# A change to a kernel

A Trainium2 kernel in raw Bass. Each change is traced through the code before it is run; then its result is given, and at the end why.

## The inputs

From the reference program:

~~~python
kernel_name = 'mk_decoder_postln_d1_seqx_r4_7557f7'
~~~

The reference program's inputs, by name, type and shape:

~~~text
x: float32 [16, 128, 1024]
ctx_4096: float32 [16, 128, 1024]
L0_attn_w_q: float32 [1024, 1024]
L0_attn_w_k: float32 [1024, 1024]
L0_attn_w_v: float32 [1024, 1024]
L0_attn_w_out: float32 [1024, 1024]
L0_xattn_weight: float32 [128, 128, 3]
L0_ffn_w_gate: float32 [2752, 1024]
L0_ffn_w_up: float32 [2752, 1024]
L0_ffn_w_down: float32 [1024, 2752]
~~~

## The kernel

This version passes the check below. Parts that the changes do not touch are left out, as marked.

~~~python
from contextlib import ExitStack
import numpy as np
import concourse.bass as bass
from concourse import mybir
P = 128
B, S, D = 16, 128, 1024
H, HD = 16, 64
KT = D // P
I = 2752
IT = -(-I // P)
HALF = 512
WCH = 16
CW = D * I // WCH // P
WPB = 8
PASS = 3 * WCH // WPB
PITCH = 1032
MAGIC = 12582912.0
FIT = 2.0 ** 14
FOLD = 2.0 ** -21
EPS_LN, EPS_Q, EPS_COS = 1e-5, 1e-5, 1e-8
ALU = mybir.AluOpType
ACT = mybir.ActivationFunctionType
F32 = mybir.dt.float32
BF16 = mybir.dt.bfloat16
F16 = mybir.dt.float16
# ... lines 26 to 28 left out
AX_X = mybir.AxisListType.X
RADD = bass.bass_isa.ReduceOp.add
RMAX = bass.bass_isa.ReduceOp.max
CHUNKS = [(c * HALF, min(HALF, I - c * HALF)) for c in range(-(-I // HALF))]
HT_USES = ((0, 6), (6, 12), (12, 17), (17, 22))
HQ_NEEDS = [-(-min(hi * P, I) * 4 // I) for _, hi in HT_USES]
def apart(eng):
    eng.nop(nofuse=True)
class Steps:
    def __init__(self, eng, sem):
        self.eng, self.sem, self.start, self.turn, self.n = eng, sem, 0, 0, 0
    def done(self, ins):
        ins.then_inc(self.sem, 1)
        self.n += 1
        return self.n
    def wait(self, n):
        self.eng.wait_ge(self.sem, self.start + self.turn + n)
    def loop(self, turn, per):
        self.start, self.turn, self.n, self.per = self.start + self.n, turn * per, 0, per
    def end_loop(self, turns, name):
        if self.n != self.per:
            raise ValueError(f"{name}: {self.n} steps in a turn, {self.per} said")
        self.start, self.turn, self.n = self.start + turns * self.per, 0, 0
DVE_TURN = {"sum": 17, "cut": 27, "plain": 17}
POOL_TURN = {"sum": 10, "cut": 10, "plain": 10}
DVE_TURN2 = 23
def decoder(nc, x, ctx, wqT, wkT, wvT, woT, w_ffn, conv_w, cos, sin, causal, ident, select, out):
    x1_dram = nc.dram_tensor("x1_scratch", (B, S, D), F32, kind="Internal").ap()
    sim_dram = nc.dram_tensor("sim_scratch", (B, 3, 3, PITCH), BF16, kind="Internal").ap()
    tern_dram = nc.dram_tensor("ternary_scratch", (3 * WCH, P, CW), U8, kind="Internal").ap()
    with ExitStack() as stack:
        def sb(name, shape, dt):
            return stack.enter_context(nc.sbuf_tensor(name, shape, dt))
        def sem(name):
            return stack.enter_context(nc.semaphore(name))
        ps = stack.enter_context(nc.psum_tensor("ps", [P, 8, HALF], F32))
# ... lines 65 to 67 left out
        expo = sb("expo", [P, 2, 9], F32)
        wsc = sb("wsc", [P, 3], F32)
        magic = sb("magic", [P, 1], F32)
        weights = sb("weights", [P, 4 * KT + 2, D], F32)
        w_parts = weights[:, 0:4 * KT].rearrange("p j n -> p (j n)").bitcast(F16) \
            .rearrange("p (m k a n) -> p m k a n", m=4, k=KT, a=2)
        prob, probT = (weights[:, 4 * KT + j].rearrange("p (a t n) -> p a t n", a=2, t=4) for j in range(2))
        wqkv = weights[:, 0:3 * KT].rearrange("p j n -> p (j n)")
        w8 = wqkv.bitcast(FP8)
        gate8 = w8[:, 0:KT * I].rearrange("p (k n) -> p k n", k=KT)
        up8 = w8[:, KT * I:2 * KT * I].rearrange("p (k n) -> p k n", k=KT)
        down8 = w8[:, 2 * KT * I:2 * KT * I + IT * D].rearrange("p (k n) -> p k n", k=IT)
        over_qkv = [(2 * KT * I + IT * D) // 4]
        over_out = [3 * KT * D]
        def over(area, words):
            area[0] += words
            return weights[:].rearrange("p j n -> p (j n)")[:, area[0] - words:area[0]]
# ... lines 85 to 98 left out
        def hquarter(a, buf=hbuf):
            return buf[:, a * (I // 4):(a + 1) * (I // 4)]
        wsq = sb("wsq", [P, 4, KT], F32)
        wnorm = sb("wnorm", [P, 4, 4], F32)
# ... lines 103 to 115 left out
        v = sb("v", [P, D], F32)
        qkT = sb("qkT", [P, 2, 4, P], F32)
        negmax = sb("negmax", [P, 2, 4], F32)
        rowsum = sb("rowsum", [P, H], F32)
        rinv = sb("rinv", [P, H], F32)
        o = sb("o", [P, D], F32)
        oT = sb("oT", [P, 2, KT, P], F16)
        xres = sb("xres", [P, D], F32)
        stats = sb("stats", [P, 2, 6], F32)
        mv = sb("mv", [P, 2], F32)
        rstd = sb("rstd", [P, 2], F32)
        ctx9 = sb("ctx9", [P, 9, P], F32)
        sq = sb("sq", [P, 9, P], F32)
        nsq = sb("nsq", [P, 9], F32)
# ... lines 130 to 156 left out
        w_scale = sem("w_scale")
        w_high = sem("w_high")
        w_split = sem("w_split")
# ... lines 160 to 166 left out
        xres_loaded = sem("xres_loaded")
        x1_stored = sem("x1_stored")
# ... lines 169 to 221 left out
        def tr_pair(b, j):
            return 91 + j if isinstance(b, int) and b == B - 1 else b * 6 + (2 + j)
        def pj_uses(n, j):
            return j // 2 if isinstance(n, int) and n == 0 else n * 4 + (j // 2 - 1)
        def pj_out(b):
            return 4 * B - 1 if isinstance(b, int) and b == B - 1 else b * 4 + 6
        def o_parts(b):
            return 2 * B if isinstance(b, int) and b == B - 1 else b * 2 + 3
        PJ, TR, SC, OB = 0, 2, 4, 6
        TH, AC = 4, 6
        def turns(eng, body, steps=None, between=None, per=None):
            for mode, lo, hi in (("sum", 0, PASS), ("cut", PASS, 2 * PASS), ("plain", 2 * PASS, B - 2)):
                if between is not None and mode == "cut":
                    between()
                if mode != "plain":
                    body(lo, mode, True, True)
                    lo += 1
                with eng.Fori(lo, hi) as b:
                    if steps is not None:
                        steps.loop(b - lo, per[mode])
                    body(b, mode, True, True)
                if steps is not None:
                    steps.end_loop(hi - lo, mode)
            body(B - 2, "plain", True, False)
            body(B - 1, "plain", False, False)
        block = stack.enter_context(nc.Block())
        @block.sync
        def _(sp):
# ... lines 250 to 264 left out
            def load_x1(n):
                sp.dma_start(x1p[:, 1:D + 1], x1_dram[bass.ds(n, 1)].rearrange("o s d -> s (o d)")).then_inc(x1_loaded, 16)
                sp.dma_start(sims, sim_dram[bass.ds(n, 1), :, :, 0:D].rearrange("o q r t -> (o q r) t")).then_inc(sims_loaded, 16)
            def turn(b, mode, has_next, has_next2):
                def w_load(c):
                    sp.wait_ge(wch_free[c % 2], b * (WPB // 2) + c // 2)
                    idx = b * WPB + c if mode == "sum" else (b - PASS) * WPB + c
                    sp.dma_start(wch[:, c % 2], w_ffn[bass.ds(idx, 1)].rearrange("o p n -> p (o n)")) \
                        .then_inc(wch_loaded[c % 2], 16)
                def w_store(c):
                    u = b - PASS
                    sp.wait_ge(wch_free[c % 2], b * (WPB // 2) + c // 2 + 1)
                    apart(sp)
                    sp.dma_start(tern_dram[bass.ds(u * WPB + c, 1)].rearrange("o p n -> p (o n)"), tern[:, c % 2].bitcast(U8)) \
                        .then_inc(tern_stored[c % 2], 16)
# ... lines 280 to 282 left out
                if has_next2:
                    sp.wait_ge(parts_ready, b * 2 + 2)
                    sp.dma_start(x_in[:], x[bass.ds(b + 2, 1)].rearrange("o s d -> s (o d)")).then_inc(x_loaded, 16)
                sp.wait_ge(ctx_squared, b)
                sp.wait_ge(ctx_mult, b)
                row = ctx[bass.ds(b, 1)].rearrange("o (p j) c -> p (o j) c", j=8)
                sp.dma_start(ctx9[:, 0:8], row).then_inc(ctx_loaded, 16)
                sp.dma_start(ctx9[0:P - 1, 8:9], row[1:P, 0:1]).then_inc(ctx_loaded, 16)
                sp.wait_ge(x1_stored, b * 16)
                sp.dma_start(xres[:], x[bass.ds(b, 1)].rearrange("o s d -> s (o d)")).then_inc(xres_loaded, 16)
                if not has_next:
                    for m, w8m in enumerate((gate8, up8)):
                        src = tern_dram[m * WCH:(m + 1) * WCH].rearrange("r p n -> (r p n)").rearrange("(k p n) -> p k n", p=P, n=I)
                        for t in (0, 4):
                            sp.dma_start(w8m[:, t:t + 4].bitcast(U8), src[:, t:t + 4]).then_inc(ffn_in, 16)
                    src = tern_dram[2 * WCH:3 * WCH].rearrange("r p n -> (r p n)").rearrange("(i n) -> i n", n=D)
# ... lines 299 to 312 left out
                        if mode == "cut":
                            w_store(c - 2)
                        w_load(c)
                    if mode == "cut":
                        w_store(WPB - 2)
                        w_store(WPB - 1)
                if not has_next:
                    sp.wait_ge(pair_free[0], 1)
                    load_x1(1)
                sp.wait_ge(sims_ready, b + 1)
                for j, row in ((0, 1), (1, 2), (1, 0)):
                    off = 1 if row == 0 else 0
                    dst = sim_dram[bass.ds(b, 1), :, row, off:off + D].rearrange("o q (p t) -> p (o q) t", t=8)
                    sp.dma_start(dst, simp[:, :, j]).then_inc(sims_stored, 16)
                sp.wait_ge(x1_ready, b + 1)
                sp.dma_start(x1_dram[bass.ds(b, 1)].rearrange("o s d -> s (o d)"), xres[:]).then_inc(x1_stored, 16)
            turns(sp, turn)
            sp.wait_ge(x1_stored, 16 * B)
            sp.wait_ge(sims_stored, 16 * 3 * (B + 1))
            def turn2(i, load):
                if load:
                    sp.wait_ge(pair_free[0], i * 4 + 5)
                    load_x1(i + 2)
                sp.wait_ge(out_ready, i + 1)
                sp.dma_start(out[bass.ds(i, 1)].rearrange("o s d -> s (o d)"), y[:]).then_inc(out_stored, 16)
            turn2(0, True)
            with sp.Fori(1, B - 2) as i:
# ... lines 340 to 344 left out
        def _(pe):
            def transposes(pair, tiles, first_wait=None):
                for w in range(2):
                    pe.wait_ge(tr_free[w], pair)
                    for t in range(4):
                        ins = nc.tensor.transpose(ps[:, TR + w, t * P:(t + 1) * P], tiles[4 * w + t], idf[:])
                    ins.then_inc(tr_full[w], 1)
            def parts_T(pair, cut):
                pe.wait_ge(parts_ready, cut)
                for w in range(2):
                    pe.wait_ge(tr_free[w], pair)
                    bank = ps[:, TR + w].bitcast(F16)
                    for t in range(KT):
                        ins = nc.tensor.transpose(bank[:, t * P:(t + 1) * P], parts[:, w, t * P:(t + 1) * P], idh[:])
                    ins.then_inc(tr_full[w], 1)
            def product(bank, partsT, weights, half):
                for t in range(KT):
                    for a, w in ((0, 0), (0, 1), (1, 0)):
                        ins = nc.tensor.matmul(ps[:, bank], partsT[:, a, t], weights[:, t, w, half * HALF:(half + 1) * HALF],
                                               start=(t == 0 and a + w == 0), stop=(t == KT - 1 and a == 1))
                return ins
            def qkv(n, j):
                m, half = ((0, 0), (1, 0), (0, 1), (1, 1), (2, 0), (2, 1))[j]
                if j == 0:
                    for w in range(2):
                        pe.wait_ge(tr_free[w], n * 6 - 4)
                pe.wait_ge(pj_free[j % 2], pj_uses(n, j))
                product(PJ + j % 2, xT, w_parts[:, m], half).then_inc(pj_full[j % 2], 1)
            def spread(n, kk, bank=TH):
                if kk == 0:
# ... lines 375 to 393 left out
            def xq_T(n, uses):
                pe.wait_ge(xq_ready, n + 1)
                if not (isinstance(uses, int) and uses == 0):
                    pe.wait_ge(pair_free[1], uses)
                bank = ps[:, 2].bitcast(BF16)
                for t in range(KT):
                    ins = nc.tensor.transpose(bank[:, t * P:(t + 1) * P], xq[:, t * P:(t + 1) * P], idb[:])
                ins.then_inc(pair_full[1], 1)
            def first_qkv(m):
# ... lines 403 to 406 left out
                for t in range(KT):
                    pe.wait_ge(w_split, KT * m + t + 1)
                    for half in range(2):
                        for a, w in ((0, 0), (0, 1), (1, 0)):
# ... lines 411 to 414 left out
            def turn(b, mode, has_next, has_next2):
                def proj(j):
                    if has_next:
                        qkv(b + 1, j)
                def qk_T(u):
                    pe.wait_ge(roped, 4 if isinstance(b, int) and b == 0 else b * 4 + (2 * u + 2))
                    transposes(tr_pair(b, u), [s[:, (4 * u + t) * P:(4 * u + t + 1) * P] for s in (q, k) for t in range(4)])
# ... lines 422 to 430 left out
                def prob_T(u):
                    pe.wait_ge(prob_ready, b * 2 + (u + 1))
                    transposes(tr_pair(b, 2 + u), [prob[:, r, t] for r in range(2) for t in range(4)])
# ... lines 434 to 445 left out
                def spread0(kk):
                    if not has_next:
                        if kk == 0:
                            pe.wait_ge(set_up2, 3)
                            for c in range(2):
                                pe.wait_ge(pj_free[c], pj_out(b))
                        spread(0, kk, PJ)
# ... lines 453 to 475 left out
                if isinstance(b, int) and b == 0:
                    pe.wait_ge(w_split, KT * 4)
                if not has_next:
                    pe.wait_ge(pair_free[0], 1)
                for c in range(2):
                    pe.wait_ge(pj_free[c], pj_out(b))
                    product(PJ + c, oT, w_parts[:, 3], c).then_inc(pj_full[c], 1)
                    if c == 0 and has_next2:
                        parts_T(tr_pair(b, 5), b * 2 + 4)
# ... lines 485 to 492 left out
            def turn2(i, has_next):
# ... lines 494 to 521 left out
                for t in range(IT):
                    if t in (0, 12):
                        for w in range(2):
                            pe.wait_ge(trh_free[w], i * 2 + (1 if t == 0 else 2))
                        apart(pe)
                    if t == 19 and has_next:
# ... lines 528 to 540 left out
        def _(act):
            def copy_bank1(pair, dst):
                act.wait_ge(tr_full[1], pair + 1)
                nc.scalar.copy(dst, ps[:, TR + 1].rearrange("p (t n) -> p t n", t=4)).then_inc(tr_free[1], 1)
            def low_out(pair, dst):
                act.wait_ge(tr_full[1], pair + 1)
                nc.scalar.copy(dst, ps[:, TR + 1].bitcast(F16).rearrange("p (t n) -> p t n", n=P)).then_inc(tr_free[1], 1)
            def high_x(n, cuts):
                act.wait_ge(x_scale, n + 1)
                act.wait_ge(tr_full[1], cuts)
                nc.scalar.mul(parts[:, 0], x_in[:], xfit[:, 4:5]).then_inc(parts_high, 1)
            def v_chunk(n, c):
                act.wait_ge(pj_full[c], pj_uses(n, 4 + c) + 1)
                act.wait_ge(pv_full, n * 2)
                nc.scalar.mul(v[:, c * HALF:(c + 1) * HALF], ps[:, PJ + c], FOLD).then_inc(pj_free[c], 1)
            def round_x(n):
                act.wait_ge(xs_ready, n + 1)
                nc.scalar.activation(xrnd, x2n, ACT.Identity, scale=xscale[:, 0:1], bias=magic[:, 0:1]) \
                    .then_inc(x_rounded, 1)
            def turn(b, mode, has_next, has_next2):
                def abs_chunk(c):
                    if mode == "sum":
                        act.wait_ge(wch_loaded[c % 2], b * (16 * WPB // 2) + 16 * (c // 2 + 1))
                        nc.scalar.activation(wch[:, c % 2], wch[:, c % 2], ACT.Abs,
                                             accum_out=abs_part[:, bass.ds(b * WPB + c, 1)]).then_inc(wch_free[c % 2], 1)
                def exps(u):
                    for r in range(2):
                        act.wait_ge(max_ready, b * 4 + (2 * u + r + 1))
                        for t in range(4):
                            h = 8 * u + 2 * t + r
                            ins = nc.scalar.activation(prob[:, r, t], prob[:, r, t], ACT.Exp, scale=undo[:, 0, 0:1],
                                                       bias=negmax[:, r, t:t + 1], accum_out=rowsum[:, h:h + 1])
                    ins.then_inc(prob_ready, 1)
                copy_bank1(tr_pair(b, 0), qkT[:, 1])
                act.wait_ge(scores_full, b * 2 + 1)
                copy_bank1(tr_pair(b, 1), qkT[:, 1])
                exps(0)
                act.wait_ge(ctx_loaded, b * 32 + 32)
                act.wait_ge(dots_ready, b)
                nc.scalar.square(sq[:], ctx9[:]).then_inc(ctx_squared, 1)
                abs_chunk(0)
                abs_chunk(1)
                act.wait_ge(pv_full, b * 2)
                copy_bank1(tr_pair(b, 2), probT[:, 1])
                exps(1)
                abs_chunk(2)
                abs_chunk(3)
                act.wait_ge(pv_full, b * 2 + 1)
                copy_bank1(tr_pair(b, 3), probT[:, 1])
                if not has_next:
                    round_x(0)
                abs_chunk(4)
                abs_chunk(5)
                act.wait_ge(o_ready, b * 2 + 2)
                act.wait_ge(tr_full[1], b * 6 + 2 if not isinstance(b, int) else min(6 * b + 2, 6 * B - 5))
                nc.scalar.copy(parts[:, 0], o[:]).then_inc(parts_high, 1)
                if has_next:
                    v_chunk(b + 1, 0)
                low_out(tr_pair(b, 4), oT[:, 1])
                if has_next2:
                    high_x(b + 2, tr_pair(b, 4) + 1)
                if has_next:
                    v_chunk(b + 1, 1)
                abs_chunk(6)
                abs_chunk(7)
                if has_next2:
                    low_out(tr_pair(b, 5), xT[:, 1])
            def square(n):
                m, t = n // KT, n % KT
                act.wait_ge(w_in[m][t // 2], 16)
                if n:
                    act.wait_ge(w_squared, n)
                nc.scalar.activation(sq[:, 0:8].rearrange("p a n -> p (a n)"), weights[:, n + 2], ACT.Square,
                                     accum_out=wsq[:, m, t:t + 1]).then_inc(w_squared, 1)
            def high_w(n):
                m, t = n // KT, n % KT
                act.wait_ge(w_scale, m + 1)
                if n >= 2:
                    act.wait_ge(w_split, n - 1)
                nc.scalar.mul(w_parts[:, m, t, 0], weights[:, n + 2], wnorm[:, m, 2:3]).then_inc(w_high, 1)
            act.wait_ge(x_scale, 1)
            nc.scalar.mul(parts[:, 0], x_in[:], xfit[:, 4:5]).then_inc(parts_high, 1)
            for n in range(KT):
                square(n)
            low_out(0, xT[:, 1])
            for n in range(KT, KT + 2):
                square(n)
            for n in range(4 * KT):
                if n % 4:
                    high_w(n)
                if n + KT + 2 < 4 * KT:
                    square(n + KT + 2)
                if n == 3 * KT - 2:
                    high_x(1, 1)
                if n == 3 * KT + 2:
# ... lines 636 to 639 left out
            def turn2(i, has_next):
                for c, (at, n) in enumerate(CHUNKS):
                    w = c % 2
                    act.wait_ge(pair_full[w], i * 4 + (2 + c // 2))
                    nc.scalar.activation(silu[:, w, 0:n], ps[:, 2 * w, 0:n], ACT.Silu, scale=xscale[:, 1:2]) \
                        .then_inc(silu_ready, 1)
                act.wait_ge(hs_ready, i + 1)
                for a in (0, 2):
                    nc.scalar.activation(hquarter(a), hquarter(a), ACT.Identity,
# ... lines 649 to 656 left out
        def _(dve):
            st = Steps(dve, dve_steps)
            def copy_bank0(pair, dst):
                dve.wait_ge(tr_full[0], pair + 1)
                nc.vector.tensor_copy(dst, ps[:, TR].rearrange("p (t n) -> p t n", t=4)).then_inc(tr_free[0], 1)
            def rope(n, j):
                dve.wait_ge(pj_full[j % 2], pj_uses(n, j) + 1)
                dve.wait_ge(roped, n * 4 + j)
                src = ps[:, PJ + j % 2]
                nc.vector.scalar_tensor_tensor(out=rope_c[:].rearrange("p (h d) -> p h d", d=HD),
                                               in0=src.rearrange("p (h d) -> p h d", d=HD), scalar=FOLD,
                                               in1=cosb[:].unsqueeze(1).broadcast_to([P, 8, HD]), op0=ALU.mult, op1=ALU.mult)
                src = src.rearrange("p (h i e) -> p e h i", i=HD // 2, e=2)
                dst = rope_s[:].rearrange("p (h i e) -> p e h i", i=HD // 2, e=2)
                for e in range(2):
                    ins = nc.vector.scalar_tensor_tensor(out=dst[:, e], in0=src[:, 1 - e], scalar=FOLD,
                                                         in1=sinb[:, e].unsqueeze(1).broadcast_to([P, 8, HD // 2]),
                                                         op0=ALU.mult, op1=ALU.mult)
                ins.then_inc(pj_free[j % 2], 1)
            def high_out(pair, dst):
                dve.wait_ge(tr_full[0], pair + 1)
                nc.vector.tensor_copy(dst, ps[:, TR].bitcast(F16).rearrange("p (t n) -> p t n", n=P)).then_inc(tr_free[0], 1)
            def power(dst, src):
                return nc.vector.tensor_scalar(dst.bitcast(U32), src.bitcast(U32), 0x7F800000, None, ALU.bitwise_and)
            def x_maximum(n):
                dve.wait_ge(x_loaded, n * 16 + 16)
                if not (isinstance(n, int) and n == 0):
                    dve.wait_ge(x_max_all, n)
                nc.vector.tensor_reduce(xfit[:, 0:1], x_in[:], AX_X, ALU.max, apply_absolute_value=True).then_inc(x_max, 1)
            def x_factors(n):
                dve.wait_ge(x_max_all, n + 1)
                s = st.done(nc.vector.tensor_scalar(xfit[:, 1:2], xfit[:, 6:7], 1e-30, None, ALU.max))
                st.wait(s)
                s = st.done(power(xfit[:, 2:3], xfit[:, 1:2]))
                st.wait(s)
                s = st.done(nc.vector.reciprocal(xfit[:, 3:4], xfit[:, 2:3]))
                st.wait(s)
                nc.vector.tensor_scalar(xfit[:, 4:5], xfit[:, 3:4], FIT, None, ALU.mult).then_inc(x_scale, 1)
                s = st.done(nc.vector.tensor_scalar(xfit[:, 5:6], xfit[:, 2:3], 1.0 / FIT / FOLD, None, ALU.mult))
                st.wait(s)
            def x_undo(slot):
                st.done(nc.vector.scalar_tensor_tensor(out=undo[:, slot, 0:1], in0=xfit[:, 5:6], scalar=xfit[:, 5:6],
                                                       in1=wboth[:, 0:1], op0=ALU.mult, op1=ALU.mult))
                s = st.done(nc.vector.tensor_scalar(undo[:, slot, 1:2], xfit[:, 5:6], wboth[:, 1:2], None, ALU.mult))
                st.wait(s)
            def low_x(n, cut):
                dve.wait_ge(parts_high, cut)
                nc.vector.scalar_tensor_tensor(out=parts[:, 1], in0=x_in[:], scalar=xfit[:, 4:5], in1=parts[:, 0],
                                               op0=ALU.mult, op1=ALU.subtract).then_inc(parts_ready, 1)
            def thresholds():
                dve.wait_ge(wch_free[1], PASS * WPB // 2)
# ... lines 708 to 715 left out
            def scale_steps(src):
                s = st.done(nc.vector.tensor_reduce(amax[:, 0:1], src, AX_X, ALU.max, apply_absolute_value=True))
                st.wait(s)
                s = st.done(nc.vector.tensor_scalar(amax[:, 1:2], amax[:, 0:1], EPS_Q, None, ALU.max))
                st.wait(s)
                st.done(nc.vector.tensor_scalar(amax[:, 3:4], amax[:, 1:2], 1.0 / 127.0, None, ALU.mult))
                s = st.done(nc.vector.reciprocal(amax[:, 2:3], amax[:, 1:2]))
                st.wait(s)
            def norm_sums(buf):
                for c in range(2):
                    s = st.done(nc.vector.bn_stats(stats2[:, c], buf[:, c * HALF:(c + 1) * HALF]))
                st.wait(s)
                apart(dve)
                s = st.done(nc.vector.bn_aggr(mv2[:], stats2[:].rearrange("p a b -> p (a b)")))
                st.wait(s)
                nc.vector.tensor_scalar(rstd2[:, 0:1], mv2[:, 1:2], EPS_LN, None, ALU.add).then_inc(var2_ready, 1)
            def norm_out(buf, n):
                dve.wait_ge(rstd2_ready, n)
                return nc.vector.tensor_scalar(buf, buf, mv2[:, 0:1], rstd2[:, 1:2], ALU.subtract, ALU.mult)
            def weigh(n, kk, bank=TH):
                if kk == 0:
                    dve.wait_ge(x1_loaded, n * 16 + 16)
                dve.wait_ge(spread_full, n * 3 + (kk + 1))
                nc.vector.tensor_tensor(prodG[:, kk], ps[:, bank:bank + 2].rearrange("p a n -> p (a n)"),
                                        x1p[:, kk:kk + D], ALU.mult).then_inc(weighed, 1)
            def residual(n, uses):
                dve.wait_ge(pair_full[0], uses + 1)
                if not (isinstance(n, int) and n == 0):
                    dve.wait_ge(x2_copied, n)
                nc.vector.tensor_tensor(x2n, ps[:, 0:2].rearrange("p a n -> p (a n)"), x1p[:, 1:D + 1], ALU.add) \
                    .then_inc(pair_free[0], 1)
                dve.wait_ge(pair_free[0], uses + 1)
            def scale_x(norms):
                st.wait(st.done(norm_out(x2n, norms)))
                scale_steps(x2n)
                nc.vector.tensor_scalar(xscale[:, 0:1], amax[:, 2:3], 127.0, None, ALU.mult)
                nc.vector.tensor_scalar(xscale[:, 1:3], wsc[:, 0:2], amax[:, 3:4], None, ALU.mult).then_inc(xs_ready, 1)
            def integers_x(n):
                dve.wait_ge(x_rounded, n + 1)
                nc.vector.tensor_scalar(xq, xrnd, MAGIC, 127.0, ALU.subtract, ALU.min).then_inc(xq_ready, 1)
            def xqT_out(uses):
                dve.wait_ge(pair_full[1], uses + 1)
                nc.vector.tensor_scalar(xqT, ps[:, 2].bitcast(BF16).rearrange("p (t n) -> p t n", n=P), -128.0, None,
                                        ALU.max).then_inc(pair_free[1], 1)
            def turn(b, mode, has_next, has_next2):
                def cut_chunk(c):
                    if mode == "cut":
                        u = b - PASS
                        if c == 0:
                            s = st.done(nc.vector.tensor_copy(thr[:, 0:1], thr_all[:, bass.ds(u, 1)]))
                            st.wait(s)
                            s = st.done(nc.vector.tensor_scalar(thr[:, 1:2], thr[:, 0:1], -1.0, None, ALU.mult))
                            st.wait(s)
                        dve.wait_ge(wch_free[(c + 1) % 2], b * (WPB // 2) + (c + 1) // 2)
                        dve.wait_ge(wch_loaded[c % 2], b * (16 * WPB // 2) + 16 * (c // 2 + 1))
                        apart(dve)
                        s = st.done(nc.vector.tensor_scalar(below[:], wch[:, c % 2], thr[:, 1:2], None, ALU.is_lt, saturate=False))
                        st.wait(s)
                        dve.wait_ge(tern_stored[c % 2], u * (16 * WPB // 2) + 16 * (c // 2))
                        apart(dve)
                        nc.vector.scalar_tensor_tensor(out=tern[:, c % 2], in0=wch[:, c % 2], scalar=thr[:, 0:1], in1=below[:],
                                                       op0=ALU.is_gt, op1=ALU.subtract, saturate=False).then_inc(wch_free[c % 2], 1)
                def mask_max(u):
                    dve.wait_ge(scores_full, b * 2 + (u + 1))
                    dve.wait_ge(tr_full[1], b * 6 if u == 0 else tr_pair(b, 2) + 1)
                    for r in range(2):
                        n = b * 4 + (2 * u + r + 1)
                        nc.vector.tensor_tensor(prob[:, r], ps[:, SC + r].rearrange("p (t n) -> p t n", t=4),
                                                maskb[:].unsqueeze(1).broadcast_to([P, 4, P]), ALU.min).then_inc(scores_free, 1)
                        dve.wait_ge(scores_free, n)
                        s = st.done(nc.vector.tensor_reduce(negmax[:, r], prob[:, r], AX_X, ALU.max))
                        st.wait(s)
                        nc.vector.tensor_scalar(negmax[:, r], negmax[:, r], undo[:, 0, 0:1], -1.0, ALU.mult, ALU.mult) \
                            .then_inc(max_ready, 1)
                def normalise(u):
                    dve.wait_ge(pv_full, b * 2 + (u + 1))
                    s = st.done(nc.vector.reciprocal(rinv[:, 8 * u:8 * u + 8], rowsum[:, 8 * u:8 * u + 8]))
                    st.wait(s)
                    if u == 0:
                        dve.wait_ge(tr_full[1], b * 6 + 1)
                    nc.vector.tensor_tensor(o[:, u * HALF:(u + 1) * HALF].rearrange("p (h d) -> p h d", d=HD),
                                            ps[:, OB + u].rearrange("p (h d) -> p h d", d=HD),
                                            rinv[:, 8 * u:8 * u + 8].unsqueeze(2).broadcast_to([P, 8, HD]), ALU.mult) \
                        .then_inc(o_ready, 1)
# ... lines 800 to 804 left out
                if has_next:
                    rope(b + 1, 0)
                else:
                    weigh(0, 0, PJ)
                mask_max(0)
                copy_bank0(tr_pair(b, 1), qkT[:, 0])
                cut_chunk(0)
                if has_next:
                    rope(b + 1, 1)
                else:
                    weigh(0, 1, PJ)
                dve.wait_ge(pv_full, b * 2)
                copy_bank0(tr_pair(b, 2), probT[:, 0])
                if not has_next:
                    weigh(0, 2, PJ)
                mask_max(1)
                dve.wait_ge(ctx_squared, b + 1)
                dve.wait_ge(sims_ready, b)
                nc.vector.reduce_sum(nsq[:], sq[:], AX_X).then_inc(norms_ready, 1)
                cut_chunk(1)
                if not has_next:
                    residual(0, 0)
                    norm_sums(x2n)
                normalise(0)
                copy_bank0(tr_pair(b, 3), probT[:, 0])
                if has_next:
                    rope(b + 1, 2)
                else:
                    scale_x(1)
                if has_next2:
                    x_maximum(b + 2)
                cut_chunk(2)
                if has_next:
                    rope(b + 1, 3)
                normalise(1)
                cut_chunk(3)
                dve.wait_ge(parts_high, o_parts(b))
                nc.vector.tensor_tensor(parts[:, 1], o[:], parts[:, 0], ALU.subtract).then_inc(parts_ready, 1)
                dve.wait_ge(ctx_mult, b + 1)
                nc.vector.reduce_sum(dot[:], sq[:, 0:8], AX_X).then_inc(dots_ready, 1)
                if has_next2:
                    x_factors(b + 2)
                if not has_next:
                    integers_x(0)
                dve.wait_ge(pj_full[1], b * 4 + 3)
                high_out(tr_pair(b, 4), oT[:, 0])
                cut_chunk(4)
                if has_next2:
                    low_x(b + 2, b * 2 + 4)
                    x_undo(2)
                cut_chunk(5)
                cut_chunk(6)
                dve.wait_ge(xres_loaded, b * 16 + 16)
                for c in range(2):
                    if c == 1 and not has_next:
# ... lines 860 to 874 left out
                st.wait(s)
                apart(dve)
                s = st.done(nc.vector.bn_aggr(mv[:], stats[:].rearrange("p a b -> p (a b)")))
                st.wait(s)
                nc.vector.tensor_scalar(rstd[:, 0:1], mv[:, 1:2], EPS_LN, None, ALU.add).then_inc(var_ready, 1)
                dve.wait_ge(rstd_ready, b + 1)
                nc.vector.tensor_scalar(xres[:], xres[:], mv[:, 0:1], rstd[:, 1:2], ALU.subtract, ALU.mult) \
                    .then_inc(x1_ready, 1)
            def w_sum(m):
                dve.wait_ge(w_squared, KT * (m + 1))
                nc.vector.reduce_sum(wnorm[:, m, 0:1], wsq[:, m], AX_X).then_inc(w_norm, 1)
            def w_factors(m):
                dve.wait_ge(w_norm_all, m + 1)
                st.wait(st.done(power(wnorm[:, m, 1:2], wnorm[:, m, 1:2])))
                st.wait(st.done(nc.vector.reciprocal(wnorm[:, m, 2:3], wnorm[:, m, 1:2])))
                st.done(nc.vector.tensor_scalar(wnorm[:, m, 3:4], wnorm[:, m, 1:2], 1.0 / FIT, None, ALU.mult))
                nc.vector.tensor_scalar(wnorm[:, m, 2:3], wnorm[:, m, 2:3], FIT, None, ALU.mult).then_inc(w_scale, 1)
                dve.wait_ge(w_scale, m + 1)
            def split_w(m, tiles):
                for t in tiles:
                    n = KT * m + t
                    high, low = w_parts[:, m, t, 0], w_parts[:, m, t, 1]
                    if n >= 2:
                        dve.wait_ge(w_split, n - 1)
                    if t % 4:
                        dve.wait_ge(w_high, n - n // 4)
                    else:
                        st.wait(st.done(nc.vector.tensor_scalar(high, weights[:, n + 2], wnorm[:, m, 2:3], None, ALU.mult)))
                    nc.vector.scalar_tensor_tensor(out=low, in0=weights[:, n + 2], scalar=wnorm[:, m, 2:3], in1=high,
                                                   op0=ALU.mult, op1=ALU.subtract).then_inc(w_split, 1)
            nc.vector.memset(expo[:], -0.5).then_inc(set_up, 1)
            nc.vector.memset(zrow[:], 0.0).then_inc(set_up, 1)
            nc.vector.memset(magic[:], MAGIC)
            nc.vector.memset(ctx9[96:128, 8:9], 0.0)
            dve.wait_ge(const_in, 64)
            nc.vector.tensor_copy(idh[:], idf[:])
# ... lines 911 to 938 left out
            split_w(2, range(KT - 1, KT))
            w_factors(3)
            low_x(1, 2)
            split_w(3, range(2))
            dve.wait_ge(pj_full[1], 3)
            high_out(1, xT[:, 0])
            split_w(3, range(2, KT))
            dve.wait_ge(w_split, 4 * KT)
            st.done(nc.vector.scalar_tensor_tensor(out=wboth[:, 0:1], in0=wnorm[:, 0, 3:4], scalar=HD ** -0.5,
                                                   in1=wnorm[:, 1, 3:4], op0=ALU.mult, op1=ALU.mult))
            st.wait(st.done(nc.vector.tensor_tensor(wboth[:, 1:2], wnorm[:, 2, 3:4], wnorm[:, 3, 3:4], ALU.mult)))
            x_undo(1)
            st.done(nc.vector.scalar_tensor_tensor(out=undo[:, 0, 0:1], in0=xfit[:, 7:8], scalar=xfit[:, 7:8],
                                                   in1=wboth[:, 0:1], op0=ALU.mult, op1=ALU.mult))
            st.wait(st.done(nc.vector.tensor_tensor(undo[:, 0, 1:2], xfit[:, 7:8], wboth[:, 1:2], ALU.mult)))
            turns(dve, turn, st, thresholds, DVE_TURN)
            def turn2(i, has_next):
                def h_max(c):
                    at, n = CHUNKS[c]
                    dve.wait_ge(pair_free[c % 2], i * 4 + (2 + c // 2))
                    return st.done(nc.vector.tensor_reduce(hmax[:, c:c + 1], hbuf[:, at:at + n], AX_X, ALU.max,
                                                           apply_absolute_value=True))
# ... lines 961 to 971 left out
                scale_steps(hmax[:, 0:len(CHUNKS)])
                nc.vector.tensor_scalar(hscale[:, 0:1], amax[:, 2:3], 127.0, None, ALU.mult).then_inc(hs_ready, 1)
                dve.wait_ge(hs_ready, i + 1)
                nc.vector.tensor_scalar(hscale[:, 1:2], amax[:, 3:4], wsc[:, 2:3], None, ALU.mult)
# ... lines 976 to 984 left out
                for u, (lo, hi) in enumerate(HT_USES):
                    w = u % 2
                    dve.wait_ge(trh_full[w], i * 2 + (u // 2 + 1))
                    src = ps[:, TH + w].bitcast(BF16)[:, 0:(hi - lo) * P].rearrange("p (t n) -> p t n", n=P)
                    nc.vector.tensor_scalar(hT[:, lo:hi], src, -128.0, None, ALU.max).then_inc(trh_free[w], 1)
                if has_next:
                    residual(i + 1, i * 4 + 4)
# ... lines 992 to 1002 left out
                norm_sums(y)
                norm_out(y[:], i * 2 + 3 if has_next else 2 * B).then_inc(out_ready, 1)
            turn2(0, True)
            with dve.Fori(1, B - 1) as i:
# ... lines 1007 to 1013 left out
            def rope_add(n, j):
                pool.wait_ge(pj_free[j % 2], pj_uses(n, j) + 1)
                if isinstance(n, int) and n == 0:
                    dst = (q, k)[j // 2][:, j % 2 * HALF:(j % 2 + 1) * HALF]
                else:
                    dst = (q, k)[j % 2][:, j // 2 * HALF:(j // 2 + 1) * HALF]
                    pool.wait_ge(tr_full[j % 2], tr_pair(n - 1, j // 2) + 1)
                nc.gpsimd.tensor_tensor(dst, rope_c[:], rope_s[:], ALU.add).then_inc(roped, 1)
            def x_all(n):
                pool.wait_ge(x_max, n + 1)
                if not (isinstance(n, int) and n == 0):
                    pool.wait_ge(x_scale, n)
                apart(pool)
                nc.gpsimd.partition_all_reduce(xfit[:, 6:7], xfit[:, 0:1], P, RMAX).then_inc(x_max_all, 1)
            def w_all(m):
                pool.wait_ge(w_norm, m + 1)
                st.wait(st.done(nc.gpsimd.partition_all_reduce(wnorm[:, m, 1:2], wnorm[:, m, 0:1], P, RADD)))
                st.wait(st.done(nc.gpsimd.tensor_scalar(wnorm[:, m, 1:2], wnorm[:, m, 1:2], 1e-36, None, ALU.max)))
                st.wait(st.done(nc.gpsimd.tensor_tensor(wnorm[:, m, 2:3], wnorm[:, m, 1:2], expo[:, 0, 0:1], ALU.pow)))
                nc.gpsimd.tensor_tensor(wnorm[:, m, 1:2], wnorm[:, m, 1:2], wnorm[:, m, 2:3], ALU.mult).then_inc(w_norm_all, 1)
            def rstd_out(n):
                pool.wait_ge(var2_ready, n)
                nc.gpsimd.tensor_tensor(rstd2[:, 1:2], rstd2[:, 0:1], expo[:, 0, 0:1], ALU.pow).then_inc(rstd2_ready, 1)
            def copy_x2(n):
                pool.wait_ge(xs_ready, n + 1)
                apart(pool)
                nc.gpsimd.tensor_copy(x2c[:], x2n).then_inc(x2_copied, 1)
            def turn(b, mode, has_next, has_next2):
                if has_next:
                    rope_add(b + 1, 0)
                    rope_add(b + 1, 1)
                else:
                    for w in range(2):
                        pool.wait_ge(pj_full[w], pj_uses(B - 1, 5) + 1)
                    pool.wait_ge(rstd_ready, b)
                    st.wait(st.done(nc.gpsimd.memset(down8[64:P, IT - 1], 0.0)))
                    nc.gpsimd.memset(x1p[:, 0:1], 0.0).then_inc(set_up2, 1)
                    nc.gpsimd.memset(x1p[:, D + 1:D + 2], 0.0).then_inc(set_up2, 1)
                pool.wait_ge(ctx_loaded, b * 32 + 32)
                pool.wait_ge(norms_ready, b + 1)
                nc.gpsimd.tensor_tensor(sq[:, 0:8], ctx9[:, 0:8], ctx9[:, 1:9], ALU.mult).then_inc(ctx_mult, 1)
                if has_next2:
                    x_all(b + 2)
                if not has_next:
                    rstd_out(1)
                if has_next:
                    rope_add(b + 1, 2)
                if has_next:
                    rope_add(b + 1, 3)
                pool.wait_ge(dots_ready, b + 1)
                floor, inv, part, self_, rest = (simw[:, s] for s in range(5))
                apart(pool)
                s = st.done(nc.gpsimd.tensor_scalar(floor[:, 0:9], nsq[:], EPS_COS ** 2, None, ALU.max))
                st.wait(s)
                s = st.done(nc.gpsimd.tensor_tensor(inv[:, 0:9], floor[:, 0:9], expo[:, 0], ALU.pow))
                st.wait(s)
                s = st.done(nc.gpsimd.tensor_tensor(part[:, 0:8], nsq[:, 0:8], inv[:, 0:8], ALU.mult))
                s = st.done(nc.gpsimd.tensor_tensor(part[:, 8:16], dot[:], inv[:, 0:8], ALU.mult))
                st.wait(s)
                s = st.done(nc.gpsimd.tensor_tensor(self_[:, 0:8], part[:, 0:8], inv[:, 0:8], ALU.mult))
                s = st.done(nc.gpsimd.tensor_tensor(self_[:, 8:16], part[:, 8:16], inv[:, 1:9], ALU.mult))
                st.wait(s)
                pool.wait_ge(sims_stored, b * 48 + 48)
                left = self_
                for a in range(3):
                    flat = simp[:, a].rearrange("p a b -> p (a b)")
                    apart(pool)
                    ins = nc.gpsimd.tensor_copy(flat, left)
                    if a == 2:
                        ins.then_inc(sims_ready, 1)
                        break
                    st.wait(st.done(ins))
                    st.wait(st.done(nc.gpsimd.tensor_tensor(rest, left, flat, ALU.subtract)))
                    left, rest = rest, part
                pool.wait_ge(var_ready, b + 1)
                nc.gpsimd.tensor_tensor(rstd[:, 1:2], rstd[:, 0:1], expo[:, 0, 0:1], ALU.pow).then_inc(rstd_ready, 1)
            def abs_total():
                pool.wait_ge(abs_done, 1)
                nc.gpsimd.partition_all_reduce(abs_all[:, 0:3], abs_sum[:, 0:3], P, RADD).then_inc(abs_summed, 1)
# ... lines 1093 to 1113 left out
def kernel(x, ctx_4096, L0_attn_w_q, L0_attn_w_k, L0_attn_w_v, L0_attn_w_out, L0_xattn_weight, L0_ffn_w_gate,
# ... lines 1115 to 1142 left out
    given = [nc.dram_tensor(name, a.shape, mybir.dt.from_np(a.dtype), kind="ExternalInput").ap() for name, a in arrays.items()]
    out = nc.dram_tensor("out", (B, S, D), F32, kind="ExternalOutput").ap()
# ... lines 1145 to 1147 left out
~~~

## The check

Each version is built for the chip and then run in the instruction-level simulator with its race detector on. The run must end, and the outputs must be finite and agree with the reference within bounds. A version can fail by a data race, a semaphore race, a deadlock, NaN or inf, wrong values, a read of memory that it has not written, or a refusal by the build. The simulator fills memory that was never written with NaN and refuses most reads of bytes that still belong to an earlier tile.

## Change 1, to the kernel above

~~~diff
--- before.py
+++ after.py
@@ -71,7 +71,8 @@
         weights = sb("weights", [P, 4 * KT + 2, D], F32)
         w_parts = weights[:, 0:4 * KT].rearrange("p j n -> p (j n)").bitcast(F16) \
             .rearrange("p (m k a n) -> p m k a n", m=4, k=KT, a=2)
-        prob, probT = (weights[:, 4 * KT + j].rearrange("p (a t n) -> p a t n", a=2, t=4) for j in range(2))
+        xres = weights[:, 4 * KT]
+        oT = weights[:, 4 * KT + 1].bitcast(F16).rearrange("p (a t n) -> p a t n", a=2, t=KT)
         wqkv = weights[:, 0:3 * KT].rearrange("p j n -> p (j n)")
         w8 = wqkv.bitcast(FP8)
         gate8 = w8[:, 0:KT * I].rearrange("p (k n) -> p k n", k=KT)
@@ -119,8 +120,8 @@
         rowsum = sb("rowsum", [P, H], F32)
         rinv = sb("rinv", [P, H], F32)
         o = sb("o", [P, D], F32)
-        oT = sb("oT", [P, 2, KT, P], F16)
-        xres = sb("xres", [P, D], F32)
+        prob = sb("prob", [P, 2, 4, P], F32)
+        probT = sb("probT", [P, 2, 4, P], F32)
         stats = sb("stats", [P, 2, 6], F32)
         mv = sb("mv", [P, 2], F32)
         rstd = sb("rstd", [P, 2], F32)
@@ -288,8 +289,10 @@
                 row = ctx[bass.ds(b, 1)].rearrange("o (p j) c -> p (o j) c", j=8)
                 sp.dma_start(ctx9[:, 0:8], row).then_inc(ctx_loaded, 16)
                 sp.dma_start(ctx9[0:P - 1, 8:9], row[1:P, 0:1]).then_inc(ctx_loaded, 16)
+                if isinstance(b, int) and b == 0:
+                    sp.wait_ge(w_split, 4 * KT)
                 sp.wait_ge(x1_stored, b * 16)
-                sp.dma_start(xres[:], x[bass.ds(b, 1)].rearrange("o s d -> s (o d)")).then_inc(xres_loaded, 16)
+                sp.dma_start(xres, x[bass.ds(b, 1)].rearrange("o s d -> s (o d)")).then_inc(xres_loaded, 16)
                 if not has_next:
                     for m, w8m in enumerate((gate8, up8)):
                         src = tern_dram[m * WCH:(m + 1) * WCH].rearrange("r p n -> (r p n)").rearrange("(k p n) -> p k n", p=P, n=I)
@@ -325,7 +328,7 @@
                     dst = sim_dram[bass.ds(b, 1), :, row, off:off + D].rearrange("o q (p t) -> p (o q) t", t=8)
                     sp.dma_start(dst, simp[:, :, j]).then_inc(sims_stored, 16)
                 sp.wait_ge(x1_ready, b + 1)
-                sp.dma_start(x1_dram[bass.ds(b, 1)].rearrange("o s d -> s (o d)"), xres[:]).then_inc(x1_stored, 16)
+                sp.dma_start(x1_dram[bass.ds(b, 1)].rearrange("o s d -> s (o d)"), xres).then_inc(x1_stored, 16)
             turns(sp, turn)
             sp.wait_ge(x1_stored, 16 * B)
             sp.wait_ge(sims_stored, 16 * 3 * (B + 1))
@@ -557,7 +560,16 @@
                 act.wait_ge(xs_ready, n + 1)
                 nc.scalar.activation(xrnd, x2n, ACT.Identity, scale=xscale[:, 0:1], bias=magic[:, 0:1]) \
                     .then_inc(x_rounded, 1)
+            def high_w(n):
+                m, t = n // KT, n % KT
+                act.wait_ge(w_scale, m + 1)
+                if n >= 2:
+                    act.wait_ge(w_split, n - 1)
+                nc.scalar.mul(w_parts[:, m, t, 0], weights[:, n + 2], wnorm[:, m, 2:3]).then_inc(w_high, 1)
             def turn(b, mode, has_next, has_next2):
+                def high_wo(t):
+                    if isinstance(b, int) and b == 0:
+                        high_w(3 * KT + t)
                 def abs_chunk(c):
                     if mode == "sum":
                         act.wait_ge(wch_loaded[c % 2], b * (16 * WPB // 2) + 16 * (c // 2 + 1))
@@ -578,15 +590,18 @@
                 act.wait_ge(ctx_loaded, b * 32 + 32)
                 act.wait_ge(dots_ready, b)
                 nc.scalar.square(sq[:], ctx9[:]).then_inc(ctx_squared, 1)
+                high_wo(5)
                 abs_chunk(0)
                 abs_chunk(1)
                 act.wait_ge(pv_full, b * 2)
                 copy_bank1(tr_pair(b, 2), probT[:, 1])
                 exps(1)
+                high_wo(6)
                 abs_chunk(2)
                 abs_chunk(3)
                 act.wait_ge(pv_full, b * 2 + 1)
                 copy_bank1(tr_pair(b, 3), probT[:, 1])
+                high_wo(7)
                 if not has_next:
                     round_x(0)
                 abs_chunk(4)
@@ -596,6 +611,8 @@
                 nc.scalar.copy(parts[:, 0], o[:]).then_inc(parts_high, 1)
                 if has_next:
                     v_chunk(b + 1, 0)
+                if isinstance(b, int) and b == 0:
+                    act.wait_ge(w_split, 4 * KT)
                 low_out(tr_pair(b, 4), oT[:, 1])
                 if has_next2:
                     high_x(b + 2, tr_pair(b, 4) + 1)
@@ -612,12 +629,6 @@
                     act.wait_ge(w_squared, n)
                 nc.scalar.activation(sq[:, 0:8].rearrange("p a n -> p (a n)"), weights[:, n + 2], ACT.Square,
                                      accum_out=wsq[:, m, t:t + 1]).then_inc(w_squared, 1)
-            def high_w(n):
-                m, t = n // KT, n % KT
-                act.wait_ge(w_scale, m + 1)
-                if n >= 2:
-                    act.wait_ge(w_split, n - 1)
-                nc.scalar.mul(w_parts[:, m, t, 0], weights[:, n + 2], wnorm[:, m, 2:3]).then_inc(w_high, 1)
             act.wait_ge(x_scale, 1)
             nc.scalar.mul(parts[:, 0], x_in[:], xfit[:, 4:5]).then_inc(parts_high, 1)
             for n in range(KT):
@@ -626,7 +637,7 @@
             for n in range(KT, KT + 2):
                 square(n)
             for n in range(4 * KT):
-                if n % 4:
+                if n % 4 and n < 3 * KT + 4:
                     high_w(n)
                 if n + KT + 2 < 4 * KT:
                     square(n + KT + 2)
@@ -757,7 +768,22 @@
                 dve.wait_ge(pair_full[1], uses + 1)
                 nc.vector.tensor_scalar(xqT, ps[:, 2].bitcast(BF16).rearrange("p (t n) -> p t n", n=P), -128.0, None,
                                         ALU.max).then_inc(pair_free[1], 1)
+            def split_w(m, tiles):
+                for t in tiles:
+                    n = KT * m + t
+                    high, low = w_parts[:, m, t, 0], w_parts[:, m, t, 1]
+                    if n >= 2:
+                        dve.wait_ge(w_split, n - 1)
+                    if t % 4:
+                        dve.wait_ge(w_high, n - n // 4)
+                    else:
+                        st.wait(st.done(nc.vector.tensor_scalar(high, weights[:, n + 2], wnorm[:, m, 2:3], None, ALU.mult)))
+                    nc.vector.scalar_tensor_tensor(out=low, in0=weights[:, n + 2], scalar=wnorm[:, m, 2:3], in1=high,
+                                                   op0=ALU.mult, op1=ALU.subtract).then_inc(w_split, 1)
             def turn(b, mode, has_next, has_next2):
+                def split_wo(t):
+                    if isinstance(b, int) and b == 0:
+                        split_w(3, range(t, t + 1))
                 def cut_chunk(c):
                     if mode == "cut":
                         u = b - PASS
@@ -808,11 +834,13 @@
                     weigh(0, 0, PJ)
                 mask_max(0)
                 copy_bank0(tr_pair(b, 1), qkT[:, 0])
+                split_wo(2)
                 cut_chunk(0)
                 if has_next:
                     rope(b + 1, 1)
                 else:
                     weigh(0, 1, PJ)
+                split_wo(3)
                 dve.wait_ge(pv_full, b * 2)
                 copy_bank0(tr_pair(b, 2), probT[:, 0])
                 if not has_next:
@@ -821,22 +849,26 @@
                 dve.wait_ge(ctx_squared, b + 1)
                 dve.wait_ge(sims_ready, b)
                 nc.vector.reduce_sum(nsq[:], sq[:], AX_X).then_inc(norms_ready, 1)
+                split_wo(4)
                 cut_chunk(1)
                 if not has_next:
                     residual(0, 0)
                     norm_sums(x2n)
                 normalise(0)
                 copy_bank0(tr_pair(b, 3), probT[:, 0])
+                split_wo(5)
                 if has_next:
                     rope(b + 1, 2)
                 else:
                     scale_x(1)
                 if has_next2:
                     x_maximum(b + 2)
+                split_wo(6)
                 cut_chunk(2)
                 if has_next:
                     rope(b + 1, 3)
                 normalise(1)
+                split_wo(7)
                 cut_chunk(3)
                 dve.wait_ge(parts_high, o_parts(b))
                 nc.vector.tensor_tensor(parts[:, 1], o[:], parts[:, 0], ALU.subtract).then_inc(parts_ready, 1)
@@ -847,6 +879,8 @@
                 if not has_next:
                     integers_x(0)
                 dve.wait_ge(pj_full[1], b * 4 + 3)
+                if isinstance(b, int) and b == 0:
+                    dve.wait_ge(w_split, 4 * KT)
                 high_out(tr_pair(b, 4), oT[:, 0])
                 cut_chunk(4)
                 if has_next2:
@@ -878,7 +912,7 @@
                 st.wait(s)
                 nc.vector.tensor_scalar(rstd[:, 0:1], mv[:, 1:2], EPS_LN, None, ALU.add).then_inc(var_ready, 1)
                 dve.wait_ge(rstd_ready, b + 1)
-                nc.vector.tensor_scalar(xres[:], xres[:], mv[:, 0:1], rstd[:, 1:2], ALU.subtract, ALU.mult) \
+                nc.vector.tensor_scalar(xres, xres, mv[:, 0:1], rstd[:, 1:2], ALU.subtract, ALU.mult) \
                     .then_inc(x1_ready, 1)
             def w_sum(m):
                 dve.wait_ge(w_squared, KT * (m + 1))
@@ -890,18 +924,6 @@
                 st.done(nc.vector.tensor_scalar(wnorm[:, m, 3:4], wnorm[:, m, 1:2], 1.0 / FIT, None, ALU.mult))
                 nc.vector.tensor_scalar(wnorm[:, m, 2:3], wnorm[:, m, 2:3], FIT, None, ALU.mult).then_inc(w_scale, 1)
                 dve.wait_ge(w_scale, m + 1)
-            def split_w(m, tiles):
-                for t in tiles:
-                    n = KT * m + t
-                    high, low = w_parts[:, m, t, 0], w_parts[:, m, t, 1]
-                    if n >= 2:
-                        dve.wait_ge(w_split, n - 1)
-                    if t % 4:
-                        dve.wait_ge(w_high, n - n // 4)
-                    else:
-                        st.wait(st.done(nc.vector.tensor_scalar(high, weights[:, n + 2], wnorm[:, m, 2:3], None, ALU.mult)))
-                    nc.vector.scalar_tensor_tensor(out=low, in0=weights[:, n + 2], scalar=wnorm[:, m, 2:3], in1=high,
-                                                   op0=ALU.mult, op1=ALU.subtract).then_inc(w_split, 1)
             nc.vector.memset(expo[:], -0.5).then_inc(set_up, 1)
             nc.vector.memset(zrow[:], 0.0).then_inc(set_up, 1)
             nc.vector.memset(magic[:], MAGIC)
@@ -942,8 +964,6 @@
             split_w(3, range(2))
             dve.wait_ge(pj_full[1], 3)
             high_out(1, xT[:, 0])
-            split_w(3, range(2, KT))
-            dve.wait_ge(w_split, 4 * KT)
             st.done(nc.vector.scalar_tensor_tensor(out=wboth[:, 0:1], in0=wnorm[:, 0, 3:4], scalar=HD ** -0.5,
                                                    in1=wnorm[:, 1, 3:4], op0=ALU.mult, op1=ALU.mult))
             st.wait(st.done(nc.vector.tensor_tensor(wboth[:, 1:2], wnorm[:, 2, 3:4], wnorm[:, 3, 3:4], ALU.mult)))
~~~

### Trace

1. The hunks, in order.
 - Layout: `xres` becomes `weights[:, 32]`; `oT` becomes `weights[:, 33]` viewed as F16; `prob` and `probT` leave those two slots.
 - Allocations: the own buffers of `oT` and `xres` go; `prob` and `probT`, [P, 2, 4, P] F32, come.
 - SP turn: at b = 0 a wait `w_split >= 32` stands before the `xres` load; `xres[:]` becomes `xres`, there and in the x1 store.
 - ACT: `high_w` moves up; `high_wo(5)`, `(6)`, `(7)` run in turn 0; `w_split >= 32` is awaited before `low_out(..., oT[:, 1])`; the preamble stops at n < 28.
 - DVE: `split_w` moves up; `split_wo(2)` to `(7)` are spread over turn 0; `w_split >= 32` is awaited before `high_out(..., oT[:, 0])`; the preamble loses `split_w(3, range(2, KT))` and its wait for 32.

2. Space and shapes. Removed per partition: `oT` 2·8·128·2 = 4096 B and `xres` 4096 B. Added: 2·4·128·4 = 4096 B twice. The total is unchanged. A weights slot holds 1024 F32 words, which is 2048 F16, and 2·8·128 = 2048 fits `oT`. Both views keep dim 0 as the partition.

3. What the new slots hold. Raw tile n sits in slot n + 2 (`weights[:, n + 2]`) and its parts go to slot n. Slot 32 is thus raw tile 30 and slot 33 raw tile 31, until splits 30 and 31 have read them. Can `xres` or `oT` overwrite them early? The SP wait, the ACT wait and the DVE wait each ask for `w_split` 32, which is the completion of split 31 after all the earlier ones. Those three lines close it.

4. Counts of the moved splits. Split 26 asks `w_high >= 26 - 6 = 20`. High parts from ACT with n % 4 nonzero and n ≤ 26 number 27 − 7 = 20. The preamble still does 25, 26 and 27 on ACT, and `high_w(27)` needs `w_split >= 26`, which `split_w(3, range(2))` delivers (tiles 24 and 25). Tile 28 is cut on DVE. ACT's remaining tiles 29, 30 and 31 are `high_wo(5)`, `(6)`, `(7)`. Split 31 needs `w_high >= 31 - 7 = 24`, so it needs all three. The counts agree.

5. DVE steps. Tile 28 has t % 4 == 0, so `split_wo(4)` adds one `st` step to turn 0. Does that break `DVE_TURN["sum"]` = 17? Turn 0 is the plain call `body(lo, ...)` before `eng.Fori`; `steps.loop` adds `self.n` to `start`, and `end_loop` checks only the looped body. The guard `isinstance(b, int) and b == 0` is false inside the loop, so the per-turn count stays put.

6. Waits that left the preamble. `dve.wait_ge(w_split, 32)` stood before `wboth`, which reads `wnorm[:, 3, 3:4]`. That value is an `st` step of `w_factors(3)`, and `split_w(3, range(2))` ends its tile 24 with `st.wait(st.done(...))` on a later step number, so it has landed. PE keeps `pe.wait_ge(w_split, KT * 4)` before the output product at b = 0.

7. Does ACT progress in turn 0 up to `high_wo(7)`? Its order is: `high_wo(5)`, `abs_chunk(0)`, `abs_chunk(1)`, the pair 2 copy, `exps(1)`, `high_wo(6)`, `abs_chunk(2)`, `abs_chunk(3)`, the pair 3 copy, `high_wo(7)`. Mode at b = 0 is "sum", so the chunks are live. `abs_chunk(2)` waits `wch_loaded[0] >= 0 + 16 * (1 + 1) = 32`; `abs_chunk(3)` waits the same of `wch_loaded[1]`. Each `w_load` adds 16, so these need `w_load(2)` and `w_load(3)`.

8. Where does SP issue those loads? In turn 0 SP goes through the `x_in` load, the two `ctx9` loads, then the new `sp.wait_ge(w_split, 4 * KT)`, then the `xres` load. Only after that comes the loop whose printed body is `if mode == "cut": w_store(c - 2)` followed by `w_load(c)`. Its header is among left-out lines. The stores after it are `w_store(WPB - 2)` and `w_store(WPB - 1)`, so the loop's stores must be 0 to 5 and c runs from 2 to 7. Loads 2 and 3 therefore stand behind the new wait.

9. Could load 2 come from elsewhere? Three lines at the head of the SP turn are left out and would suit loads 0 and 1. A second issue of load 2, or a preload in the left-out preamble, would upset the thresholds `b * (16 * WPB // 2) + 16 * (c // 2 + 1)`, which count exactly four loads per parity per turn: at b = 1, c = 0 the wait is 64 + 16. `w_load(2)` also waits `wch_free[0] >= 1`, which only `abs_chunk(0)` supplies in this mode. The printed loop owns loads 2 and 3.

10. The cycle, with values. SP holds at `w_split` 32. `w_split` needs split 31, DVE's `split_wo(7)`, which waits `w_high` 24. `w_high` 24 needs ACT's `high_wo(7)`. ACT is an in-order queue and stands at `abs_chunk(2)` with `wch_loaded[0]` = 16, wanting 32. That increment needs `w_load(2)`, behind SP's wait. At this point `high_wo(5)` and `high_wo(6)` are done, so `w_high` is 23 and `w_split` can reach at most 31. No engine outside the three raises either semaphore in the printed lines.

11. Before the change, could the same hold arise? The `xres` load then had only `x1_stored >= 0` as its own wait, and every split lay in the preamble, so loads 2 and 3 were free once chunks 0 and 1 were summed. The cycle is new.

12. Remaining places. After the last turn, `over_out` buffers start at slot 24; whether they reach slot 32, where the last x1 store reads `xres`, depends on left-out lines and is not judged. For ordinary turns, the `xres` load awaits `x1_stored` b·16 and `oT` is guarded as it was.

13. Weighing. The `xres` and `oT` overlay is guarded correctly, but the guard on SP stands ahead of the weight-chunk loads that ACT needs before it can make the last high part. The circular wait depends on program order alone, so it holds on every schedule, and it falls in turn 0 before any output. The forecast is a deadlock.

Verdict before the run: it deadlocks (chance of passing: 4 in 100).

### Result

The version deadlocked.

~~~text
DeadlockException: Deadlock detected!
simulate(): machine quiescent with 11 timeline(s) still parked — deadlock:
  Core 0: ACT waits for SP, SP waits for DVE, DVE waits for PE, PE waits for ACT.
  The program has branches, so an instruction said to be still to come may never run.
  Core 0: ACT is stuck at I-4045 (Activation, kernel.py:576): wch_loaded0 (Sem157) is 16 and must be >= 32. SP I-93 (DMACopy, kernel.py:273) would add 16, but comes 2 instructions after I-90, where SP is stuck; 14 more instructions would add to it.
  Core 0: SP is stuck at I-90 (EventSemaphore, just before kernel.py:295): w_split (Sem122) is 31 and must be >= 32. DVE I-4949 (TensorScalarPtr, kernel.py:781) would add 1, but comes 3 instructions after I-4944, where DVE is stuck.
  Core 0: DVE is stuck at I-4944 (Reciprocal, kernel.py:818): pv_full (Sem152) is 1 and must be >= 2. PE I-1006 (Matmult, kernel.py:446) would add 1, but comes 9 instructions after I-997, where PE is stuck; 12 more instructions would add to it.
  Core 0: PE is stuck at I-997 (EventSemaphore, just before kernel.py:446): tr_free1 (Sem142) is 5 and must be >= 6. ACT I-4050 (TensorCopy, kernel.py:547) would add 1, but comes 3 in
~~~

## Trying a fix

Step 10 found it: ACT's `wch_loaded0` 16 of 32, SP's `w_split` 31 of 32. DVE's `pv_full` 1 of 2 and PE's `tr_free1` 5 of 6 close the ring; the message then breaks off. The guarded load can follow turn 0's chunk loads; moving `high_wo` alone leaves `normalise(1)` blocked.

~~~diff
--- before.py
+++ after.py
@@ -290,8 +290,9 @@
                 sp.dma_start(ctx9[:, 0:8], row).then_inc(ctx_loaded, 16)
                 sp.dma_start(ctx9[0:P - 1, 8:9], row[1:P, 0:1]).then_inc(ctx_loaded, 16)
-                if isinstance(b, int) and b == 0:
-                    sp.wait_ge(w_split, 4 * KT)
-                sp.wait_ge(x1_stored, b * 16)
-                sp.dma_start(xres, x[bass.ds(b, 1)].rearrange("o s d -> s (o d)")).then_inc(xres_loaded, 16)
+                def load_xres():
+                    sp.wait_ge(x1_stored, b * 16)
+                    sp.dma_start(xres, x[bass.ds(b, 1)].rearrange("o s d -> s (o d)")).then_inc(xres_loaded, 16)
+                if not (isinstance(b, int) and b == 0):
+                    load_xres()
                 if not has_next:
                     for m, w8m in enumerate((gate8, up8)):
@@ -323,4 +324,7 @@
                     sp.wait_ge(pair_free[0], 1)
                     load_x1(1)
+                if isinstance(b, int) and b == 0:
+                    sp.wait_ge(w_split, 4 * KT)
+                    load_xres()
                 sp.wait_ge(sims_ready, b + 1)
                 for j, row in ((0, 1), (1, 2), (1, 0)):
~~~

In turn 0 all chunk loads now precede the `w_split` wait, so ACT reaches the pair 3 copy and `high_wo(7)`, PE raises `pv_full`, and DVE finishes split 31 before it asks for `xres_loaded`. Later turns keep their order, so `w_store(7)` cannot block `xres`. Counts and space are unchanged. The risk is a race in the last turn, should a left-out `over_out` buffer reach slot 32 or 33. A pass is more likely than not. Chance of passing: 72 in 100.

The patched version passed the check.

The run confirms that the deadlock is gone and shows no second fault; the patched version was not run on a chip. The patch cures the fault: the `w_split` guard stays, behind the chunk loads. It gives up only the early place of turn 0's `xres` load on SP. The feared race over slots 32 and 33 did not show. That the chunk loads all come first leans on a left-out loop header, as steps 8 and 9 inferred.

## Why change 1 failed

The deciding rule comes from the code and the message: an increment placed behind a wait on one queue cannot satisfy that wait, directly or through other engines. Before the change, the preamble finished every split, and no wait on `w_split` stood before the `xres` load of turn 0.

A chip would hang too (not run): the Trainium skill names unsatisfiable semaphore waits as a cause of hangs.

The trace in hindsight. The forecast was right. Steps 8 to 10 decided it and hold. Step 6 has one slip: in `split_w` the `st.wait(st.done(...))` of tile 24 stands before the tile's low part, not at its end; its conclusion stands. Step 10 is incomplete: it joins SP, DVE and ACT directly through `w_high`, a real dependence, while the reported cycle also passes through PE, since DVE stops earlier, at `normalise(1)`.

Steps 8 and 9 inferred the left-out loop header; SP's I-93, reported two instructions past the stuck wait, confirms that a later load was blocked. Step 12 left open whether buffers over the weights reach slot 32. The deadlock does not settle that; the patched version keeps `xres` and `oT` in their slots and passed the check.

To carry over. When a wait is added to an engine's queue, list every later semaphore increment on that queue, those of its DMAs included, and check whether the awaited semaphore can reach its count without them, directly and through the other engines.
